# A change to a kernel

A Trainium2 kernel in Tile for eight cores. Each change is traced through the code before it is run; then its result is given, and at the end why.

## The inputs

From the reference program:

~~~python
kernel_name = 'mk_adj_ffn_d1_adj_r2_a4f6fe'
~~~

The reference program's inputs, by name, type and shape, before any split over the cores:

~~~text
x: bfloat16 [32, 256, 128]
adj: bfloat16 [256, 256]
L0_gnn_W1: bfloat16 [256, 128]
L0_gnn_b1: bfloat16 [256]
L0_gnn_g1: bfloat16 [256]
L0_gnn_be1: bfloat16 [256]
L0_gnn_W2: bfloat16 [128, 256]
L0_gnn_b2: bfloat16 [128]
L0_gnn_g2: bfloat16 [128]
L0_gnn_be2: bfloat16 [128]
L0_ffn_Wg: bfloat16 [128, 8]
L0_ffn_bg: bfloat16 [8]
L0_ffn_W1: bfloat16 [8, 128, 256]
L0_ffn_b1: bfloat16 [8, 256]
L0_ffn_W2: bfloat16 [8, 256, 128]
L0_ffn_b2: bfloat16 [8, 128]
~~~

## The kernel

This version passes the check below. Lines that stand in the diff are not repeated here, as marked.

~~~python
import concourse.bass as bass
import concourse.tile as tile
from concourse import mybir
from concourse.replica_groups import (
    PhysicalAddress,
    logical_to_physical_core_id,
    get_dma_mask_from_physical,
)
ACT = mybir.ActivationFunctionType
ALU = mybir.AluOpType
AX = mybir.AxisListType
F32 = mybir.dt.float32
BF16 = mybir.dt.bfloat16
PE = mybir.EngineType.PE
ACTE = mybir.EngineType.Activation
DVE = mybir.EngineType.DVE
POOL = mybir.EngineType.Pool
SP = mybir.EngineType.SP
EPS = 1e-5
E, D, H, P = 8, 128, 256, 128
def input_shard_spec():
    return {"x": (("core_a", "core_b", "hbm"), None, None)}
def kernel(tc: tile.TileContext, ins: dict, outs: list) -> None:
    nc = tc.nc
    out = outs[0]
    x = ins["x"]
    groups = [list(range(8))]
    GT = ((0, 1), (2, 3, 4, 5), (6, 7))
    with (
        tc.sbuf_pool(name="const", bufs=1) as cp,
        tc.sbuf_pool(name="work", bufs=1) as wp,
        tc.sbuf_pool(name="hbuf", bufs=5) as hp,
        tc.psum_pool(name="pacc", bufs=1) as pa,
    ):
        a_sb = cp.tile([P, 2, 256], BF16, name="a_sb")
        nc.scalar.dma_start(out=a_sb[:], in_=ins["adj"].rearrange("(p c) m -> p c m", c=2))
        x_sb = cp.tile([P, 8, D], BF16, name="x_sb")
        xh = [x_sb[:, 4 * h:4 * h + 4] for h in range(2)]
        for hf in range(2):
            nc.sync.dma_start(
                out=xh[hf].rearrange("p (b c) d -> p b c d", c=2),
# ... lines 42 to 63 stand in the diff
        nc.sync.dma_start(out=fb2[:], in_=ins["L0_ffn_b2"][:, :])
# ... lines 65 to 71 stand in the diff
                rank = arm.logical % 8
                if rank == 0:
                    cc.wait_entry_barrier(synchronizes=[g[:] for g in gout])
                    for g in range(3):
                        bs = sorted({t // 2 for t in GT[g]})
                        for j, b in enumerate(bs):
                            nc.sync.dma_start(out=ov[:, 0, b], in_=o_sb[g][:, j * 256:(j + 1) * 256])
                        cc.wait_inc(cc.sems[g], 7 * 8, acquire=[gout[g][:, 1:]])
                        for j, b in enumerate(bs):
                            nc.sync.dma_start(out=ov[:, 1:, b], in_=gout[g][:, 1:, j * 256:(j + 1) * 256])
                else:
                    tgt = logical_to_physical_core_id(arm.logical - rank, arm.node_id_4)
                    pa0 = PhysicalAddress.from_phys(tgt, node_id=arm.node_id_4)
                    mask = get_dma_mask_from_physical(arm.pa.phys, tgt)
                    if bin(mask).count("1") == 16:
                        mask = mask & (0xFF00 if rank % 2 else 0x00FF)
                    assert bin(mask).count("1") == 8
                    for g in range(3):
                        cc.remote_dma(
# ... lines 91 to 98 stand in the diff
    nc.vector.memset(ones_bf[:], 1.0)
    eps_t = cp.tile([P, 1], F32, name="eps_t")
    nc.vector.memset(eps_t[:], EPS)
    junk1 = cp.tile([P, 1], F32, name="junk1")
    nc.scalar.activation(junk1[:], eps_t[:], ACT.Abs_reciprocal_sqrt)
    ident_f = cp.tile([P, P], F32, name="ident_f")
    nc.gpsimd.affine_select(out=ident_f[:], in_=ones[:], pattern=[[-1, P]], compare_op=ALU.is_equal, fill=0.0, base=0, channel_multiplier=1)
    ident = cp.tile([P, P], BF16, name="ident")
# ... lines 107 to 114 stand in the diff
        nc.vector.memset(z[:], 0.0)
    def rowsel(K, name):
# ... lines 117 to 149 stand in the diff
        o = GT[g].index(t)
        nc.tensor.matmul(x1p[g][:, o:o + n], lhsT=ident[:], rhs=src, start=True, stop=False, skip_group_check=True)
    with tc.psum_pool(name="p1", bufs=1) as pp:
        def sm(shape, dt, name):
            return pp.tile(shape, dt, name=name, tag="s", bufs=1)
        def hb(shape, dt, name):
# ... lines 156 to 162 stand in the diff
        def bns(h, i):
            nc.vector.bn_stats(out=lns[h][:, i], in_=xh[h][:, i])
# ... lines 165 to 171 stand in the diff
        ajunk = wp.tile([P, 512], BF16, name="ajunk")
        for c in range(2):
            nc.scalar.activation(ajunk[:, 256 * c:256 * c + 256], a_sb[:, c], ACT.Identity, accum_out=rs[:, c:c + 1])
# ... lines 175 to 199 stand in the diff
        for c in range(2):
            for c2 in range(2):
# ... lines 202 to 271 stand in the diff
                nc.vector.tensor_scalar(out=v[:, k:k + 1], in0=ps[:, k:k + 1], scalar1=ps[:, k:k + 1], scalar2=ps[:, n + k:n + k + 1], op0=ALU.mult, op1=ALU.subtract)
            r = wp.tile([P, n], F32, name=name + "r")
            nc.scalar.activation(r[:], v[:], ACT.Abs_reciprocal_sqrt, bias=eps_t[:, 0:1], scale=-1.0)
            gm = wp.tile([P, n], F32, name=name + "g")
            nc.vector.tensor_tensor(out=gm[:], in0=ps[:, 0:n], in1=gam, op=ALU.mult)
            return r, gm
        ps_g1 = sm([P, 4], F32, "ps_g1")
        nc.tensor.matmul(ps_g1[:], lhsT=gat1[:], rhs=sel1[:], start=True, stop=True)
        r1, gm1 = bn_head(ps_g1, 2, gb[:, 0:2], "b1")
        sc1 = wp.tile([P, 2], F32, name="sc1")
        t0 = wp.tile([P, 1], F32, name="t0")
        nt1 = wp.tile([P, 1], F32, name="nt1")
        nc.vector.scalar_tensor_tensor(out=t0[:], in0=r1[:, 0:1], scalar=gm1[:, 0:1], in1=gb[:, 2:3], op0=ALU.mult, op1=ALU.subtract, reverse1=True)
        nc.vector.tensor_mul(sc1[:], r1[:], gb[:, 0:2])
        nc.vector.scalar_tensor_tensor(out=nt1[:], in0=r1[:, 1:2], scalar=gm1[:, 1:2], in1=gb[:, 3:4], op0=ALU.mult, op1=ALU.subtract)
        rl = [[wp.tile([P, 512], BF16, name=f"rl{k}{q}") for q in range(2)] for k in range(2)]
        nc.scalar.activation(rl[0][0][:], ps_h[0][0][:], ACT.Relu, bias=t0[:], scale=sc1[:, 0:1])
# ... lines 289 to 295 stand in the diff
                nc.tensor.matmul(ps_o[q][:], lhsT=gwt[:, 2 + k], rhs=rl[k][q][:], start=(k == 0), stop=(k == 1))
        so = wp.tile([P, 6], F32, name="so")
        nc.vector.bn_stats(out=so[:], in_=ps_o[0][:])
        nc.scalar.activation(ajunk[:], ps_o[1][:], ACT.Square, accum_out=u_c[:, 3:4])
        nc.vector.bn_aggr(out=u_c[:, 0:2], in_=so[:])
        nc.vector.scalar_tensor_tensor(out=u_c[:, 1:2], in0=u_c[:, 0:1], scalar=u_c[:, 0:1], in1=u_c[:, 1:2], op0=ALU.mult, op1=ALU.add)
# ... lines 302 to 319 stand in the diff
        nc.vector.scalar_tensor_tensor(out=t2[:], in0=r2[:], scalar=gm2[:], in1=gb[:, 5:6], op0=ALU.mult, op1=ALU.subtract, reverse1=True)
        nc.vector.tensor_mul(sc2[:], r2[:], gb[:, 4:5])
        yT = [wp.tile([P, 256], BF16, name=f"yT{i}") for i in range(4)]
        def ymake(i):
            src = ps_o[i // 2][:, (i % 2) * 256:(i % 2) * 256 + 256]
            if i < 2:
                nc.scalar.activation(yT[i][:], src, ACT.Identity, bias=t2[:], scale=sc2[:])
            else:
                nc.vector.tensor_scalar(out=yT[i][:], in0=src, scalar1=sc2[:], scalar2=t2[:], op0=ALU.mult, op1=ALU.add)
# ... lines 329 to 334 stand in the diff
        def st_bn(g, lo, hi):
            for i in range(lo, hi):
                nc.vector.bn_stats(out=ln2[g][:, i], in_=x1p[g][:, i])
        def st_ag(g):
            for i in range(len(GT[g])):
                nc.vector.bn_aggr(out=mv2[g][:, i], in_=ln2[g][:, i])
        ymake(0)
        ymake(2)
        yadd(0)
        ymake(1)
        st_bn(0, 0, 2)
        st_ag(0)
        yadd(2)
        yadd(1)
        nc.scalar.activation(rs2[0][:], mv2[0][:, :, 1], ACT.Abs_reciprocal_sqrt, bias=eps_t[:, 0:1])
        ymake(3)
        yadd(3)
    with tc.psum_pool(name="p2", bufs=1, reuse_waits="tile") as pp:
        def sm(shape, dt, name):
            return pp.tile(shape, dt, name=name, tag="t", bufs=1)
        xT = [wp.tile([P, len(g) * P], BF16, name=f"xT{i}") for i, g in enumerate(GT)]
        maskT = [wp.tile([E, len(g) * P], BF16, name=f"maskT{i}") for i, g in enumerate(GT)]
        mbc = [wp.tile([P, E, len(g) * P], BF16, name=f"mbc{i}") for i, g in enumerate(GT)]
        def rs_pool(g):
# ... lines 359 to 384 stand in the diff
            for i in range(n):
                nc.tensor.transpose(ps_m[:, i], msk[g][:, i], ident[:])
            nc.vector.tensor_copy(maskT[g][:].rearrange("p (i f) -> p i f", i=n), ps_m[:])
        def mask_dma(g, es):
# ... lines 389 to 399 stand in the diff
        steps = []
# ... lines 401 to 407 stand in the diff
            n = 512 // len(es)
            pv = ps1[:].rearrange("p a f -> p (a f)").rearrange("p (j k n) -> p j k n", k=2, n=n)
# ... lines 410 to 422 stand in the diff
                in1=m.unsqueeze(2).to_broadcast([P, len(es), 2, n]), op=ALU.mult)
            hms[s] = hm[:].rearrange("p (j k n) -> p j k n", k=2, n=n)
        def down(s):
            g, es = steps[s]
            for i in range(len(GT[g])):
# ... lines 428 to 483 stand in the diff
~~~

## The check

Each version is built for the chip and then run in the instruction-level simulator with its race detector on. The run must end, and the outputs must be finite and agree with the reference within bounds. A version can fail by a data race, a semaphore race, a deadlock, NaN or inf, wrong values, a read of memory that it has not written, or a refusal by the build. The simulator fills memory that was never written with NaN and refuses most reads of bytes that still belong to an earlier tile. Tile gives a tile its slot at its first write; tiles of one tag take their slots in the order in which the code first writes them, while other ready work may be reordered; a deadlock over slots is found when the kernel is built.

## Change 1, to the kernel above

~~~diff
--- before.py
+++ after.py
@@ -42,22 +42,23 @@
                 in_=x[2 * hf:2 * hf + 2].rearrange("b (p c) d -> p b c d", c=2),
             )
         gw1 = cp.tile([P, 2, D], BF16, name="gw1")
-        nc.scalar.dma_start(out=gw1[:], in_=ins["L0_gnn_W1"].rearrange("(k h) d -> h k d", k=2))
+        nc.sync.dma_start(out=gw1[:], in_=ins["L0_gnn_W1"].rearrange("(k h) d -> h k d", k=2))
         gw2 = cp.tile([P, H], BF16, name="gw2")
-        nc.scalar.dma_start(out=gw2[:], in_=ins["L0_gnn_W2"][:, :])
+        nc.sync.dma_start(out=gw2[:], in_=ins["L0_gnn_W2"][:, :])
         grow = cp.tile([6, P], BF16, name="grow")
         nc.sync.dma_start(out=grow[0:2], in_=ins["L0_gnn_g1"].rearrange("(k h) -> k h", k=2))
         nc.sync.dma_start(out=grow[2:4], in_=ins["L0_gnn_be1"].rearrange("(k h) -> k h", k=2))
         nc.sync.dma_start(out=grow[4:5], in_=ins["L0_gnn_g2"].rearrange("(o d) -> o d", o=1))
         nc.sync.dma_start(out=grow[5:6], in_=ins["L0_gnn_be2"].rearrange("(o d) -> o d", o=1))
-        NW = E * H + E
         w1v = ins["L0_ffn_W1"].rearrange("e d h -> d e h")
-        fw1 = cp.tile([P, NW], BF16, name="fw1")
-        nc.sync.dma_start(out=fw1[:, 0:E * H].rearrange("d (e h) -> d e h", e=E), in_=w1v)
-        nc.sync.dma_start(out=fw1[:, E * H:], in_=ins["L0_ffn_Wg"][:, :])
-        fr0 = cp.tile([P, NW], BF16, name="fr0")
-        nc.sync.dma_start(out=fr0[:, 0:E * H].rearrange("d (e h) -> d e h", e=E), in_=w1v[0:1].to_broadcast([P, E, H]))
-        nc.sync.dma_start(out=fr0[:, E * H:], in_=ins["L0_ffn_Wg"][0:1, :].to_broadcast([P, E]))
+        wg = cp.tile([P, E], BF16, name="wg")
+        nc.sync.dma_start(out=wg[:], in_=ins["L0_ffn_Wg"][:, :])
+        fw1 = cp.tile([P, E * H], BF16, name="fw1")
+        nc.sync.dma_start(out=fw1[:].rearrange("d (e h) -> d e h", e=E), in_=w1v)
+        fr0 = cp.tile([P, E * H], BF16, name="fr0")
+        nc.sync.dma_start(out=fr0[:].rearrange("d (e h) -> d e h", e=E), in_=w1v[0:1].to_broadcast([P, E, H]))
+        bgb = cp.tile([P, E], BF16, name="bgb")
+        nc.sync.dma_start(out=bgb[:], in_=ins["L0_ffn_bg"].rearrange("(o e) -> o e", o=1).to_broadcast([P, E]))
         fw2 = cp.tile([P, E, 2, D], BF16, name="fw2")
         nc.sync.dma_start(out=fw2[:], in_=ins["L0_ffn_W2"].rearrange("e (k h) d -> h e k d", k=2))
         fb2 = cp.tile([E, D], BF16, name="fb2")
@@ -65,7 +66,7 @@
         o_sb = [wp.tile([P, len(g) * D], BF16, name=f"o_sb{i}") for i, g in enumerate(GT)]
         gout = [wp.tile([P, 8, len(g) * D], BF16, name=f"gout{i}") for i, g in enumerate(GT)]
         with tc.manual_schedule(engines={PE, ACTE, DVE}):
-            _body(tc, nc, ins, cp, wp, hp, pa, groups, GT, o_sb, a_sb, x_sb, xh, gw1, gw2, grow, fw1, fr0, fw2, fb2)
+            _body(tc, nc, ins, cp, wp, hp, pa, groups, GT, o_sb, a_sb, x_sb, xh, gw1, gw2, grow, wg, bgb, fw1, fr0, fw2, fb2)
         ov = out.rearrange("(r b) (p c) d -> p r b (c d)", r=8, c=2)
         with tc.collective(replica_groups=groups, shared_outs=[g[:] for g in gout], sems=3) as cc:
             for arm in tc.SwitchCoreId([POOL, SP]):
@@ -91,8 +92,7 @@
                             gout[g][:, rank], o_sb[g][:], remote_sem=cc.sems[g],
                             pid=pa0.pnc, routing_id=pa0.rid, dma_engine_mask=mask,
                         )
-def _body(tc, nc, ins, cp, wp, hp, pa, groups, GT, o_sb, a_sb, x_sb, xh, gw1, gw2, grow, fw1, fr0, fw2, fb2):
-    NW = E * H + E
+def _body(tc, nc, ins, cp, wp, hp, pa, groups, GT, o_sb, a_sb, x_sb, xh, gw1, gw2, grow, wg, bgb, fw1, fr0, fw2, fb2):
     ones = cp.tile([P, P], F32, name="ones")
     nc.vector.memset(ones[:], 1.0)
     ones_bf = cp.tile([P, P], BF16, name="ones_bf")
@@ -107,8 +107,8 @@
     nc.gpsimd.affine_select(out=ident[:], in_=ones_bf[:], pattern=[[-1, P]], compare_op=ALU.is_equal, fill=0.0, base=0, channel_multiplier=1)
     mhalf = cp.tile([P, 4], F32, name="mhalf")
     nc.vector.memset(mhalf[:], -0.5)
-    st_c = wp.tile([P, 6], F32, name="st_c")
-    sg = wp.tile([P, 6], F32, name="sg")
+    st_c = wp.tile([P, 8], F32, name="st_c")
+    sg = wp.tile([P, 8], F32, name="sg")
     u_c = wp.tile([P, 4], F32, name="u_c")
     rsum = wp.tile([P, 2, 4], F32, name="rsum")
     for z in (st_c, sg, u_c, rsum):
@@ -117,33 +117,40 @@
         t = cp.tile([8 * K, K], F32, name=name)
         nc.vector.tensor_reduce(out=t[:], in_=ident_f[0:8 * K, 0:8 * K].rearrange("p (r j) -> p j r", j=K), axis=AX.X, op=ALU.add)
         return t
-    s6 = rowsel(6, "s6")
-    sel1 = cp.tile([48, 4], F32, name="sel1")
+    s8 = rowsel(8, "s8")
+    sel1 = cp.tile([64, 4], F32, name="sel1")
     s4 = rowsel(4, "s4")
     sel2 = cp.tile([32, 2], F32, name="sel2")
-    s2 = wp.tile([48, 2], F32, name="s2")
-    nc.vector.tensor_add(s2[:], s6[:, 0:4:2], s6[:, 1:4:2])
-    nc.vector.tensor_scalar_mul(sel1[:, 1:4:2], s6[:, 4:6], 0.125)
+    s2 = wp.tile([64, 2], F32, name="s2")
+    nc.vector.tensor_reduce(out=s2[:, 0:1], in_=s8[:, 0:4], axis=AX.X, op=ALU.add)
+    nc.vector.tensor_reduce(out=s2[:, 1:2], in_=s8[:, 4:6], axis=AX.X, op=ALU.add)
+    nc.vector.tensor_scalar_mul(sel1[:, 1:4:2], s8[:, 6:8], 0.125)
     nc.vector.tensor_scalar_mul(s4[:, 0:2], s4[:, 0:2], 1.0 / 16)
     nc.vector.tensor_scalar_mul(sel1[:, 0:4:2], s2[:], 1.0 / 8192)
     nc.vector.scalar_tensor_tensor(out=sel2[:], in0=s4[:, 2:4], scalar=1.0 / 8192, in1=s4[:, 0:2], op0=ALU.mult, op1=ALU.add)
+    cm = cp.tile([P, P], BF16, name="cm")
+    nc.gpsimd.tensor_scalar(out=cm[:], in0=ident_f[:], scalar1=1.0 / P, scalar2=None, op0=ALU.subtract)
     esel = cp.tile([E, E, P], BF16, name="esel")
-    nc.vector.tensor_copy(esel[:], ident_f[0:E, 0:E].unsqueeze(2).to_broadcast([E, E, P]))
+    nc.gpsimd.tensor_copy(esel[:], ident_f[0:E, 0:E].unsqueeze(2).to_broadcast([E, E, P]))
     xn2 = [wp.tile([P, len(g), D], BF16, name=f"xn2_{i}") for i, g in enumerate(GT)]
     for t in xn2:
         nc.gpsimd.memset(t[:, :, 0:1], 1.0)
-    st1 = wp.tile([6, P], F32, name="st1")
-    gat1 = wp.tile([48, P], F32, name="gat1")
+    st1 = wp.tile([8, P], F32, name="st1")
+    gat1 = wp.tile([64, P], F32, name="gat1")
     st2 = wp.tile([4, P], F32, name="st2")
     gat2 = wp.tile([32, P], F32, name="gat2")
-    x1p = [pa.tile([P, len(g), D], F32, name=f"x1p{i}") for i, g in enumerate(GT)]
+    x1p = [pa.tile([P, len(g), D], F32, name=f"x1p{i}")[:] for i, g in enumerate(GT[:2])]
+    x1z = pa.tile([P, 2 * D + 8 * E], F32, name="x1z")
+    x1p.append(x1z[:, 0:2 * D].rearrange("p (t d) -> p t d", t=2))
+    zps = x1z[:, 2 * D:].rearrange("p (t e) -> p t e", t=8)
     def tok(t):
         for g, ts in enumerate(GT):
             if t in ts:
                 return x1p[g][:, ts.index(t)]
-    def warm(n):
+    def warm(n, cols=512, dst=None):
+        dst = x1p[1].rearrange("p t d -> p (t d)") if dst is None else dst
         for _ in range(n):
-            nc.tensor.matmul(x1p[2][:].rearrange("p t d -> p (t d)"), lhsT=ones_bf[:], rhs=ones_bf[:].unsqueeze(1).to_broadcast([P, 2, P]), start=True, stop=True, skip_group_check=True)
+            nc.tensor.matmul(dst[:, 0:cols], lhsT=ones_bf[:], rhs=ones_bf[:].unsqueeze(1).to_broadcast([P, cols // P, P]), start=True, stop=True, skip_group_check=True)
     def resid(t, n):
         src = x_sb[:, t:t + n]
         g = [i for i, ts in enumerate(GT) if t in ts][0]
@@ -156,7 +163,6 @@
             return pp.tile(shape, dt, name=name, tag="h", bufs=4)
         mv = [wp.tile([P, 4, 2], F32, name=f"mv{h}") for h in range(2)]
         rstd = [wp.tile([P, 4], F32, name=f"rstd{h}") for h in range(2)]
-        rd = [wp.tile([P, 2, 2], F32, name=f"rd{h}") for h in range(2)]
         nm = [wp.tile([P, 4], F32, name=f"nm{h}") for h in range(2)]
         xs = [[wp.tile([P, D], BF16, name=f"xs{h}_{i}") for i in range(4)] for h in range(2)]
         lns = [wp.tile([P, 4, 6], F32, name=f"lns{h}") for h in range(2)]
@@ -165,7 +171,16 @@
         def bna(h):
             for i in range(4):
                 nc.vector.bn_aggr(out=mv[h][:, i], in_=lns[h][:, i])
-        warm(8)
+        def ln1_scale(h):
+            nc.scalar.activation(rstd[h][:], mv[h][:, :, 1], ACT.Abs_reciprocal_sqrt, bias=eps_t[:, 0:1])
+            nc.vector.scalar_tensor_tensor(out=nm[h][:], in0=mv[h][:, :, 0], scalar=-1.0, in1=rstd[h][:], op0=ALU.mult, op1=ALU.mult)
+        def ln1_tile(h, i, act):
+            sc = rstd[h][:, i:i + 1]
+            if act:
+                nc.scalar.activation(xs[h][i][:], xh[h][:, i], ACT.Identity, bias=nm[h][:, i:i + 1], scale=sc)
+            else:
+                nc.vector.tensor_scalar(out=xs[h][i][:], in0=xh[h][:, i], scalar1=mv[h][:, i, 0:1], scalar2=sc, op0=ALU.subtract, op1=ALU.mult)
+        warm(7)
         a0 = wp.tile([P, 2, 256], BF16, name="a0")
         nc.gpsimd.affine_select(out=a0[:], in_=a_sb[:], pattern=[[1, 2], [-1, 256]], compare_op=ALU.not_equal, fill=0.0, base=0, channel_multiplier=2)
         rs = wp.tile([P, 2], F32, name="rs")
@@ -175,25 +190,35 @@
         for i in range(4):
             bns(0, i)
         bna(0)
-        nc.scalar.activation(rstd[0][:], mv[0][:, :, 1], ACT.Abs_reciprocal_sqrt, bias=eps_t[:, 0:1])
+        bns(1, 0)
+        ln1_scale(0)
         ps_cs = sm([P, 2], F32, "ps_cs")
         av = a0[:].rearrange("p c (q k) -> p c k q", k=2)
         for c in range(2):
             for c2 in range(2):
                 nc.tensor.matmul(ps_cs[:, c:c + 1], lhsT=av[:, c2, c], rhs=ones_bf[:, 0:1], start=(c2 == 0), stop=(c2 == 1))
-        bns(1, 0)
         deg = wp.tile([P, 2], F32, name="deg")
         nc.vector.tensor_add(deg[:], rs[:], ps_cs[:])
         dinv = wp.tile([P, 2], F32, name="dinv")
         nc.scalar.activation(dinv[:], deg[:], ACT.Abs_reciprocal_sqrt, bias=ones[:, 0:1])
+        ln1_tile(0, 0, False)
+        ln1_tile(0, 3, True)
         bns(1, 1)
-        bns(1, 2)
         dd = [wp.tile([P, P], BF16, name=f"dd{c}") for c in range(2)]
         for c in range(2):
             nc.vector.tensor_scalar(out=dd[c][:], in0=ident[:], scalar1=dinv[:, c:c + 1], scalar2=None, op0=ALU.mult)
+        ln1_tile(0, 1, False)
+        bns(1, 2)
         bns(1, 3)
         bna(1)
-        nc.scalar.activation(rstd[1][:], mv[1][:, :, 1], ACT.Abs_reciprocal_sqrt, bias=eps_t[:, 0:1])
+        ps_w = sm([P, 4, P], BF16, "ps_w")
+        for k in range(2):
+            nc.tensor.transpose(ps_w[:, k], gw1[:, k], ident[:])
+            nc.tensor.transpose(ps_w[:, 2 + k], gw2[:, k * P:(k + 1) * P], ident[:])
+        gwt = wp.tile([P, 4, P], BF16, name="gwt")
+        nc.scalar.copy(gwt[:], ps_w[:])
+        gwf = wp.tile([P, 4, P], F32, name="gwf")
+        nc.gpsimd.tensor_copy(gwf[:], gwt[:])
         aw = a_sb[:].rearrange("p c (q k) -> p c k q", k=2)
         ps_at = [hb([P, 2, P], F32, f"ps_at{c}") for c in range(2)]
         at = [wp.tile([P, 256], BF16, name=f"at{c}") for c in range(2)]
@@ -202,70 +227,51 @@
                 nc.tensor.matmul(ps_at[c][:, c2], lhsT=aw[:, c2, c], rhs=dd[c2][:], start=True, stop=(c2 != c))
                 if c2 == c:
                     nc.tensor.matmul(ps_at[c][:, c2], lhsT=ident[:], rhs=dd[c2][:], start=False, stop=True)
-        for c in range(2):
-            nc.scalar.copy(at[c][:].rearrange("p (k q) -> p k q", k=2), ps_at[c][:])
-        def ln1_scale(h):
-            nc.vector.tensor_mul(rd[h][:], rstd[h][:].rearrange("p (b c) -> p b c", c=2), dinv[:].unsqueeze(1).to_broadcast([P, 2, 2]))
-            nc.vector.scalar_tensor_tensor(out=nm[h][:], in0=mv[h][:, :, 0], scalar=-1.0, in1=rd[h][:].rearrange("p b c -> p (b c)"), op0=ALU.mult, op1=ALU.mult)
-        def ln1_tile(h, i, act):
-            sc = rd[h][:].rearrange("p b c -> p (b c)")[:, i:i + 1]
-            if act:
-                nc.scalar.activation(xs[h][i][:], xh[h][:, i], ACT.Identity, bias=nm[h][:, i:i + 1], scale=sc)
-            else:
-                nc.vector.tensor_scalar(out=xs[h][i][:], in0=xh[h][:, i], scalar1=mv[h][:, i, 0:1], scalar2=sc, op0=ALU.subtract, op1=ALU.mult)
-        ln1_scale(0)
-        ln1_tile(0, 0, False)
-        ln1_tile(0, 1, False)
-        ln1_tile(0, 3, True)
+            nc.scalar.activation(at[c][:].rearrange("p (k q) -> p k q", k=2), ps_at[c][:], ACT.Identity, scale=dinv[:, c:c + 1])
         ln1_tile(0, 2, False)
         ln1_scale(1)
         ln1_tile(1, 0, False)
+        ln1_tile(1, 3, True)
         ln1_tile(1, 1, False)
-        ln1_tile(1, 3, True)
         ln1_tile(1, 2, False)
-        ps_w = sm([P, 4, P], BF16, "ps_w")
-        for k in range(2):
-            nc.tensor.transpose(ps_w[:, k], gw1[:, k], ident[:])
-            nc.tensor.transpose(ps_w[:, 2 + k], gw2[:, k * P:(k + 1) * P], ident[:])
-        gwt = wp.tile([P, 4, P], BF16, name="gwt")
-        nc.scalar.copy(gwt[:], ps_w[:])
-        gwf = wp.tile([P, 4, P], F32, name="gwf")
-        nc.gpsimd.tensor_copy(gwf[:], gwt[:])
-        ps_agg = [hb([P, 2, 256], F32, f"ps_agg{h}") for h in range(2)]
-        for h in range(2):
-            for b in range(2):
-                for c in range(2):
-                    nc.tensor.matmul(ps_agg[h][:, b], lhsT=xs[h][2 * b + c][:], rhs=at[c][:], start=(c == 0), stop=(c == 1))
-        aggT = [wp.tile([P, 512], BF16, name=f"aggT{h}") for h in range(2)]
-        nc.scalar.activation(aggT[0][:], ps_agg[0][:].rearrange("p b n -> p (b n)"), ACT.Identity, accum_out=sg[:, 0:1])
-        nc.vector.tensor_scalar(out=aggT[1][:], in0=ps_agg[1][:].rearrange("p b n -> p (b n)"), scalar1=1.0, scalar2=0.0, op0=ALU.mult, op1=ALU.add, accum_out=sg[:, 1:2])
+        ps_gw = sm([P, 14], F32, "ps_gw")
+        nc.tensor.matmul(ps_gw[:, 0:6], lhsT=grow[:], rhs=ident[0:6, 0:6], start=True, stop=True)
+        nc.tensor.matmul(ps_gw[:, 6:14], lhsT=cm[:], rhs=wg[:], start=True, stop=True)
+        aggT = wp.tile([P, 4, 256], BF16, name="aggT")
+        gb = wp.tile([P, 14], F32, name="gb")
+        for b in range(4):
+            ps_agg = hb([P, 256], F32, f"ps_agg{b}")
+            for c in range(2):
+                nc.tensor.matmul(ps_agg[:], lhsT=xs[b // 2][2 * (b % 2) + c][:], rhs=at[c][:], start=(c == 0), stop=(c == 1))
+            if b % 2 == 0:
+                nc.scalar.activation(aggT[:, b], ps_agg[:], ACT.Identity, accum_out=sg[:, b:b + 1])
+            else:
+                nc.vector.tensor_scalar(out=aggT[:, b], in0=ps_agg[:], scalar1=1.0, scalar2=0.0, op0=ALU.mult, op1=ALU.add, accum_out=sg[:, b:b + 1])
+        nc.vector.tensor_copy(gb[:], ps_gw[:])
         ps_h = [[None, None], [None, None]]
         s12 = wp.tile([P, 2, 6], F32, name="s12")
         for q in range(2):
             for k in (1, 0):
                 ps_h[k][q] = hb([P, 512], F32, f"ps_h{k}{q}")
-                nc.tensor.matmul(ps_h[k][q][:], lhsT=gwt[:, k], rhs=aggT[q][:], start=True, stop=True)
-            nc.scalar.activation(ajunk[:], ps_h[0][q][:], ACT.Square, accum_out=st_c[:, 2 + q:3 + q])
+                nc.tensor.matmul(ps_h[k][q][:], lhsT=gwt[:, k], rhs=aggT[:, 2 * q:2 * q + 2].rearrange("p b n -> p (b n)"), start=True, stop=True)
+            nc.scalar.activation(ajunk[:], ps_h[0][q][:], ACT.Square, accum_out=st_c[:, 4 + q:5 + q])
             nc.vector.bn_stats(out=s12[:, q], in_=ps_h[1][q][:])
-        nc.vector.bn_aggr(out=st_c[:, 4:6], in_=s12[:].rearrange("p a s -> p (a s)"))
-        nc.vector.scalar_tensor_tensor(out=st_c[:, 5:6], in0=st_c[:, 4:5], scalar=st_c[:, 4:5], in1=st_c[:, 5:6], op0=ALU.mult, op1=ALU.add)
-        ps_s1 = sm([6, P], F32, "ps_s1")
+        nc.vector.bn_aggr(out=st_c[:, 6:8], in_=s12[:].rearrange("p a s -> p (a s)"))
+        nc.vector.scalar_tensor_tensor(out=st_c[:, 7:8], in0=st_c[:, 6:7], scalar=st_c[:, 6:7], in1=st_c[:, 7:8], op0=ALU.mult, op1=ALU.add)
+        ps_s1 = sm([8, P], F32, "ps_s1")
         nc.tensor.matmul(ps_s1[:], lhsT=sg[:], rhs=gwf[:, 0], start=True, stop=False)
-        warm(2)
+        warm(4, 256)
         nc.tensor.matmul(ps_s1[:], lhsT=st_c[:], rhs=ident_f[:], start=False, stop=True)
         nc.vector.tensor_copy(st1[:], ps_s1[:])
         with tc.collective(replica_groups=groups, shared_outs=[gat1[:]], sems=1) as cc:
             inc = cc.remote_dma_broadcast_einops(gat1[:], st1[:], remote_sem=cc.sems[0], repeat="R p f -> S (R p) f")
             cc.wait_inc(cc.sems[0], inc, acquire=[gat1[:]])
-        ps_g = sm([P, 6], F32, "ps_g")
-        nc.tensor.matmul(ps_g[:], lhsT=grow[:], rhs=ident[0:6, 0:6], start=True, stop=True)
-        gb = wp.tile([P, 6], F32, name="gb")
-        nc.vector.tensor_copy(gb[:], ps_g[:])
-        resid(0, 2)
-        resid(2, 4)
-        fw1p = wp.tile([P, NW], BF16, name="fw1p")
+        fw1p = wp.tile([P, E * H], BF16, name="fw1p")
+        wgc = wp.tile([P, 2 * E], BF16, name="wgc")
+        nc.vector.tensor_copy(wgc[:, 0:E], gb[:, 6:14])
+        nc.vector.tensor_tensor(out=wgc[:, E:], in0=gb[:, 6:14], in1=wgc[:, 0:E], op=ALU.subtract)
         nc.vector.tensor_tensor(out=fw1p[:, 0:1024], in0=fw1[:, 0:1024], in1=fr0[:, 0:1024], op=ALU.subtract)
-        warm(2)
+        warm(4)
         def bn_head(ps, n, gam, name):
             v = wp.tile([P, n], F32, name=name + "v")
             for k in range(n):
@@ -289,7 +295,7 @@
         nc.vector.tensor_scalar(out=rl[1][0][:], in0=ps_h[1][0][:], scalar1=sc1[:, 1:2], scalar2=nt1[:], op0=ALU.mult, op1=ALU.max)
         nc.scalar.activation(rl[0][1][:], ps_h[0][1][:], ACT.Relu, bias=t0[:], scale=sc1[:, 0:1], accum_out=rsum[:, 0, 2:3])
         nc.vector.scalar_tensor_tensor(out=rl[1][1][:], in0=ps_h[1][1][:], scalar=sc1[:, 1:2], in1=nt1[:].to_broadcast([P, 512]), op0=ALU.mult, op1=ALU.max, accum_out=rsum[:, 1, 2:3])
-        warm(3)
+        warm(6)
         ps_o = [hb([P, 512], F32, f"ps_o{q}") for q in range(2)]
         for q in range(2):
             for k in range(2):
@@ -302,18 +308,31 @@
         ps_s2 = sm([4, P], F32, "ps_s2")
         for k in range(2):
             nc.tensor.matmul(ps_s2[:], lhsT=rsum[:, k], rhs=gwf[:, 2 + k], start=(k == 0), stop=False)
+        warm(1, 256)
         nc.tensor.matmul(ps_s2[:], lhsT=u_c[:], rhs=ident_f[:], start=False, stop=True)
         nc.vector.tensor_copy(st2[:], ps_s2[:])
         with tc.collective(replica_groups=groups, shared_outs=[gat2[:]], sems=1) as cc:
             inc = cc.remote_dma_broadcast_einops(gat2[:], st2[:], remote_sem=cc.sems[0], repeat="R p f -> S (R p) f")
             cc.wait_inc(cc.sems[0], inc, acquire=[gat2[:]])
-        nc.vector.tensor_tensor(out=fw1p[:, 1024:NW], in0=fw1[:, 1024:NW], in1=fr0[:, 1024:NW], op=ALU.subtract)
-        nc.sync.dma_start(out=fw1p[0:1, 0:E * H], in_=ins["L0_ffn_b1"].rearrange("(o e) h -> o (e h)", o=1))
-        nc.sync.dma_start(out=fw1p[0:1, E * H:], in_=ins["L0_ffn_bg"].rearrange("(o e) -> o e", o=1))
-        warm(5)
+        nc.vector.tensor_tensor(out=fw1p[:, 1024:], in0=fw1[:, 1024:], in1=fr0[:, 1024:], op=ALU.subtract)
+        nc.sync.dma_start(out=fw1p[0:1, :], in_=ins["L0_ffn_b1"].rearrange("(o e) h -> o (e h)", o=1))
+        xTr = [wp.tile([P, 4, P], BF16, name=f"xTr{h}") for h in range(2)]
+        for h in range(2):
+            ps_xt = hb([P, 4, P], BF16, f"ps_xt{h}")
+            for i in range(4):
+                nc.tensor.transpose(ps_xt[:, i], xh[h][:, i], ident[:])
+            nc.scalar.copy(xTr[h][:], ps_xt[:])
+        resid(0, 2)
         resid(6, 2)
+        def zadd(t, lhsT):
+            for j in range(2):
+                nc.tensor.matmul(zps[:, t], lhsT=lhsT, rhs=wgc[:, j * E:(j + 1) * E], start=False, stop=False, skip_group_check=True)
+        for t in range(8):
+            zadd(t, xTr[t // 4][:, t % 4])
         ps_g2 = sm([P, 2], F32, "ps_g2")
         nc.tensor.matmul(ps_g2[:], lhsT=gat2[:], rhs=sel2[:], start=True, stop=True)
+        warm(4, 256)
+        resid(2, 4)
         r2, gm2 = bn_head(ps_g2, 1, gb[:, 4:5], "b2")
         sc2 = wp.tile([P, 1], F32, name="sc2")
         t2 = wp.tile([P, 1], F32, name="t2")
@@ -329,6 +348,8 @@
         def yadd(i):
             for c in range(2):
                 nc.tensor.matmul(tok(2 * i + c), lhsT=yT[i][:, c * P:(c + 1) * P], rhs=ident[:], start=False, stop=False, skip_group_check=True)
+            for c in range(2):
+                zadd(2 * i + c, yT[i][:, c * P:(c + 1) * P])
         mv2 = [wp.tile([P, len(g), 2], F32, name=f"mv2_{i}") for i, g in enumerate(GT)]
         rs2 = [wp.tile([P, len(g)], F32, name=f"rs2_{i}") for i, g in enumerate(GT)]
         ln2 = [wp.tile([P, len(g), 6], F32, name=f"ln2_{i}") for i, g in enumerate(GT)]
@@ -359,26 +380,22 @@
             ve = wp.tile([P, len(GT[g])], F32, name=f"ve{g}")
             nc.vector.tensor_scalar_add(ve[:], mv2[g][:, :, 1], EPS)
             nc.gpsimd.tensor_tensor(out=rs2[g][:], in0=ve[:], in1=mhalf[:, 0:len(GT[g])], op=ALU.pow)
-        def ln2_apply(g):
-            n = len(GT[g])
-            ps_x = sm([P, n, P], BF16, f"ps_x{g}")
-            for i in range(n):
-                nc.vector.tensor_scalar(out=xn2[g][:, i, 1:], in0=x1p[g][:, i, 1:], scalar1=mv2[g][:, i, 0:1], scalar2=rs2[g][:, i:i + 1], op0=ALU.subtract, op1=ALU.mult)
-                nc.tensor.transpose(ps_x[:, i], xn2[g][:, i], ident[:])
-            nc.vector.tensor_copy(xT[g][:].rearrange("p (i f) -> p i f", i=n), ps_x[:])
-        sc_ps, msk = {}, {}
-        def gate_mm(g):
-            n = len(GT[g])
-            sc_ps[g] = sm([P, n, E], F32, f"ps_gt{g}")
-            for i in range(n):
-                nc.tensor.matmul(sc_ps[g][:, i], lhsT=xT[g][:, i * P:(i + 1) * P], rhs=fw1p[:, E * H:], start=True, stop=True)
+        msk, top, sco = {}, {}, {}
+        zs = wp.tile([P, 8, E], F32, name="zs")
+        def gate_score(g, part):
+            n, t = len(GT[g]), GT[g][0]
+            if part == 0:
+                sco[g] = wp.tile([P, n, E], F32, name=f"sco{g}")
+                nc.vector.tensor_tensor(out=sco[g][:], in0=zs[:, t:t + n], in1=rs2[g][:].unsqueeze(2).to_broadcast([P, n, E]), op=ALU.mult)
+            else:
+                nc.vector.tensor_tensor(out=sco[g][:], in0=sco[g][:], in1=bgb[:].unsqueeze(1).to_broadcast([P, n, E]), op=ALU.add)
         def gate_top(g):
             n = len(GT[g])
-            top = wp.tile([P, n, 8], F32, name=f"top{g}")
+            top[g] = wp.tile([P, n, 8], F32, name=f"top{g}")
             msk[g] = wp.tile([P, n, E], BF16, name=f"mask{g}")
             for i in range(n):
-                nc.vector.max(out=top[:, i], in_=sc_ps[g][:, i])
-            nc.vector.tensor_tensor(out=msk[g][:], in0=sc_ps[g][:], in1=top[:, :, 1:2].to_broadcast([P, n, E]), op=ALU.is_ge)
+                nc.vector.max(out=top[g][:, i], in_=sco[g][:, i])
+            nc.vector.tensor_tensor(out=msk[g][:], in0=sco[g][:], in1=top[g][:, :, 1:2].to_broadcast([P, n, E]), op=ALU.is_ge)
         def gate_T(g):
             n = len(GT[g])
             ps_m = sm([E, n, P], BF16, f"ps_m{g}")
@@ -389,11 +406,12 @@
             n = len(GT[g]) * P
             for e in es:
                 nc.sync.dma_start(out=mbc[g][:, e], in_=maskT[g][e:e + 1, :].unsqueeze(1).to_broadcast([1, P, n]))
-        def mask_pe(g, e):
-            ps_b = sm([P, 2, 256], F32, f"ps_b{g}{e}")
-            for j in range(2):
+        def mask_pe(g, e, n):
+            w = len(GT[g]) * P
+            ps_b = sm([P, n, w], F32, f"ps_b{g}{e}")
+            for j in range(n):
                 nc.tensor.matmul(ps_b[:, j], lhsT=esel[:, e + j], rhs=maskT[g][:], start=True, stop=True)
-            nc.vector.tensor_copy(mbc[g][:, e:e + 2], ps_b[:])
+            nc.scalar.copy(mbc[g][:, e:e + n], ps_b[:])
         def bias2(g):
             for i in range(len(GT[g])):
                 nc.tensor.matmul(x1p[g][:, i], lhsT=maskT[g][:, i * P:(i + 1) * P], rhs=fb2[:], start=False, stop=False, skip_group_check=True)
@@ -401,7 +419,7 @@
         for g, ts in enumerate(GT):
             w = 1 if len(ts) == 4 else 2
             steps += [(g, tuple(range(e, e + w))) for e in range(0, E, w)]
-        hgs, hms = {}, {}
+        hgs, hms, pss, xcp = {}, {}, {}, []
         def up(s):
             g, es = steps[s]
             ps1 = pp.tile([P, 2, 512], F32, name=f"ps1_{s}", tag="b", bufs=2)
@@ -410,13 +428,11 @@
             for j, e in enumerate(es):
                 for k in range(2):
                     nc.tensor.matmul(pv[:, j, k], lhsT=fw1p[:, e * H + k * P:e * H + (k + 1) * P], rhs=xT[g][:], start=True, stop=True)
-            hg = hp.tile([P, 1024], BF16, name="hg", tag="hg")
-            nc.scalar.activation(hg[:], ps1[:].rearrange("p a f -> p (a f)"), ACT.Gelu)
-            hgs[s] = hg
+            pss[s] = ps1
         def mul(s):
             g, es = steps[s]
             n = 512 // len(es)
-            hm = hp.tile([P, 1024], BF16, name="hm", tag="hm")
+            hm = hp.tile([P, 1024], BF16, name="hm", tag="hm", bufs=4)
             m = mbc[g][:, es[0]:es[-1] + 1]
             nc.vector.tensor_tensor(
                 out=hm[:].rearrange("p (j k n) -> p j k n", k=2, n=n), in0=hgs[s][:].rearrange("p (j k n) -> p j k n", k=2, n=n),
@@ -428,56 +444,92 @@
                 for j, e in enumerate(es):
                     for k in range(2):
                         nc.tensor.matmul(x1p[g][:, i], lhsT=hms[s][:, j, k, i * P:(i + 1) * P], rhs=fw2[:, e, k], start=False, stop=(e == E - 1 and k == 1), skip_group_check=True)
-        ln2_apply(0)
-        gate_mm(0)
+        def ln2_norm(g, i):
+            nc.vector.tensor_scalar(out=xn2[g][:, i, 1:], in0=x1p[g][:, i, 1:], scalar1=mv2[g][:, i, 0:1], scalar2=rs2[g][:, i:i + 1], op0=ALU.subtract, op1=ALU.mult)
+        def ln2_T(g, eng):
+            n = len(GT[g])
+            ps_x = sm([P, n, P], BF16, f"ps_x{g}")
+            for i in range(n):
+                nc.tensor.transpose(ps_x[:, i], xn2[g][:, i], ident[:])
+            eng(xT[g][:].rearrange("p (i f) -> p i f", i=n), ps_x[:])
+        def gelu(s):
+            g, es = steps[s]
+            hg = hp.tile([P, 1024], BF16, name="hg", tag="hg", bufs=7)
+            nc.scalar.activation(hg[:], pss[s][:].rearrange("p a f -> p (a f)"), ACT.Gelu)
+            hgs[s] = hg
+        def evac(g):
+            nc.scalar.copy(o_sb[g][:], x1p[g].rearrange("p t d -> p (t d)"))
+        vcopy, acopy = nc.vector.tensor_copy, nc.scalar.copy
+        ln2_norm(0, 0)
+        ln2_norm(0, 1)
+        ln2_T(0, lambda o, i: xcp.append((o, i)))
+        nc.vector.tensor_copy(zs[:], zps)
+        gate_score(0, 0)
+        vcopy(*xcp.pop())
+        gate_score(0, 1)
+        gate_top(0)
         up(0)
+        gelu(0)
         st_bn(1, 0, 2)
-        gate_top(0)
+        gate_T(0)
+        mask_dma(0, range(4, E))
+        up(1)
+        mask_pe(0, 0, 2)
+        gelu(1)
         st_bn(1, 2, 4)
-        gate_T(0)
-        mask_dma(0, range(4, 8))
         st_ag(1)
         rs_pool(1)
-        mask_pe(0, 0)
-        up(1)
-        mask_pe(0, 2)
+        mask_pe(0, 2, 2)
+        up(2)
+        gelu(2)
         bias2(0)
         mul(0)
-        ln2_apply(1)
-        up(2)
         down(0)
-        gate_mm(1)
-        mul(1)
-        gate_top(1)
-        up(3)
-        down(1)
-        gate_T(1)
-        mask_dma(1, range(E))
-        bias2(1)
-        mul(2)
-        up(4)
-        down(2)
         st_bn(2, 0, 2)
         st_ag(2)
         rs_pool(2)
+        up(3)
+        gelu(3)
+        gate_score(1, 0)
+        ln2_norm(1, 0)
+        gate_score(1, 1)
+        ln2_norm(1, 1)
+        gate_top(1)
+        ln2_norm(1, 2)
+        ln2_norm(1, 3)
+        gate_T(1)
+        mask_dma(1, range(1, E))
+        mul(1)
+        ln2_T(1, acopy)
+        down(1)
+        up(4)
+        gelu(4)
+        mask_pe(1, 0, 1)
+        mul(2)
+        down(2)
+        up(5)
+        gelu(5)
+        bias2(1)
         mul(3)
-        up(5)
         down(3)
-        nc.vector.tensor_copy(o_sb[0][:], x1p[0][:].rearrange("p t d -> p (t d)"))
-        ln2_apply(2)
-        gate_mm(2)
+        evac(0)
+        gate_score(2, 0)
+        ln2_norm(2, 0)
+        gate_score(2, 1)
+        ln2_norm(2, 1)
+        gate_top(2)
         for s in range(4, 16):
             mul(s)
-            if s == 4:
-                gate_top(2)
+            down(s)
             if s + 2 < 16:
                 up(s + 2)
-            down(s)
+                gelu(s + 2)
+            if s == 4:
+                ln2_T(2, vcopy)
             if s == 5:
                 gate_T(2)
                 mask_dma(2, range(E))
             if s == 6:
                 bias2(2)
-            if s == 11:
-                nc.vector.tensor_copy(o_sb[1][:], x1p[1][:].rearrange("p t d -> p (t d)"))
-        nc.scalar.copy(o_sb[2][:], x1p[2][:].rearrange("p t d -> p (t d)"))
+        evac(1)
+        nc.scalar.copy(o_sb[2][:], x1p[2].rearrange("p t d -> p (t d)"))
~~~

### Trace

1. The hunks in order.
 - Loads: `gw1` and `gw2` move to the sync queue. `wg`, `fw1`, `fr0` and `bgb` are split out of the old NW-wide tiles.
 - `_body` takes `wg, bgb`, and `NW` goes.
 - Statistics: `st_c` and `sg` become [P, 8], `st1` [8, P], `gat1` and `sel1` 64 rows. `cm` is new, and `esel` moves to gpsimd.
 - PSUM: `x1p[2]` becomes columns 0:256 of `x1z`, with `zps` in columns 256:320. `warm` now targets `x1p[1]`.
 - LN1: `rd` goes, and `dinv` is applied in the copy to `at`. Tags "s" and "h" are reordered.
 - Aggregation: four `ps_agg` tiles, one `aggT`, and `ps_gw` [P, 14].
 - Collective windows: `wgc`, `xTr`, `ps_xt` and `zadd`. The `resid` calls move.
 - p2: the gate comes from `zs`, `gelu` is split from `up`, `mask_pe` gets a count, and the order is rewritten.

2. Loads. Does anything still use the old extra columns? `fw1p` is now [P, 2048]; it is subtracted over 0:1024 and 1024:, then row 0 is overwritten by the `L0_ffn_b1` DMA. The gate no longer reads `fw1p[:, E * H:]`; `wg` and `bgb` are written by their own DMAs. `NW`, `rd`, `s6` and `ps_g` have no remaining printed use.

3. Do the wider statistics select the right rows? `ps_s1` rows 0..3 are `sg` times `gwf[:, 0]`, the sums of h for k=0, one per batch. `st_c` columns 0:4 and `sg` columns 4:8 stay zero from the memset. Rows 4 and 5 are the sums of squares for k=0; rows 6 and 7 hold the mean and second moment for k=1.
 `s2[:, 0:1]` sums `s8[:, 0:4]` and `s2[:, 1:2]` sums `s8[:, 4:6]`, both over 8192 = 8 cores × 1024 columns. `sel1[:, 0:4:2]` gets them; `sel1[:, 1:4:2]` gets rows 6 and 7 times 0.125. The columns read mean k0, mean k1, second moment k0, second moment k1, as `bn_head(ps_g1, 2, ...)` expects in `ps[:, k]` and `ps[:, n + k]`. `rowsel(8)` indexes 64 rows as (r j), matching `"R p f -> S (R p) f"`.

4. Is the adjacency still normalised on both sides? `ps_at[c][:, c2]` contracts `aw[:, c2, c]` with `dd[c2]`, so its free index carries the destination `dinv` and its partition m is node 2m+c. `scale=dinv[:, c:c + 1]` gives the other factor. Formerly `rd` put that same factor on `xs`, so it is moved, not lost. `nm` is now minus mean times `rstd`, consistent with `sc = rstd`.

5. Tag "s", one slot: ps_cs, ps_w, ps_gw, ps_s1, ps_g1, ps_s2, ps_g2. `ps_w` waits for the `deg` addition. DVE reaches `deg` after `nm[0]`, which waits on ACT's `rstd[0]`, and ACT issues that before `dinv`. `ps_gw` waits for `gwt`, on ACT ahead of the `at` activations. `ps_s1` waits for `nc.vector.tensor_copy(gb[:], ps_gw[:])`, on DVE ahead of the `bn_stats` of `ps_h`. No wait points backwards.

6. Tag "h", four slots: at0, at1, agg0..3, h10, h00, h11, h01, o0, o1, xt0, xt1. agg2 and agg3 need the `at` reads, which precede. h10 needs agg0's ACT read; h01 needs agg3's DVE read, placed before the `bn_stats`. When xt0 is written, o0 and o1 are still live until `ymake`, but the other two slots held `ps_h` tiles whose last readers are the `rl` instructions, already ahead of `ps_o`. Two slots serve the two `ps_xt` tiles, so this closes. The total is 3 + 1 + 4 = 8 banks; in p2 it is 3 + 1 + 4 = 8.

7. `zps` is never given start=True. Does it add onto stale data? PE order is `resid(6, 2)` and then `for t in range(8): zadd(...)`. The PSUM page of the Trainium skill states that a first matmul clears the bits of the whole 2 KiB bank over the quadrants it writes; `resid` writes 128 partitions. So `zadd(0)`, j=0, overwrites `zps[:, 0]` and j=1 adds; t=4 and t=7 likewise, each in its own 8 columns.
 Does a later start=True hit that bank? `warm` now writes `x1p[1]`, and `resid(2, 4)` and `resid(0, 2)` go to other banks. Nothing clears it again. `x1z` uses 320 of 512 fp32 columns.

8. Can `warm` spoil `x1p[1]`? The last one, `warm(4, 256)` after `ps_g2`, precedes `resid(2, 4)`, whose start=True overwrites all 512 columns. No later warm is printed. Shapes: cols 512 gives rhs [P, 4, P], and 256 gives [P, 2, P].

9. Are the gate values right? `cm` is I − 1/128; 127/128 and 1/128 are exact in bf16. `ps_gw[:, 6:14]` is therefore Wg with its column mean removed. `wgc` holds a bf16 high part and remainder. `zps[:, t]` sums the transposed x tile and the `yT` slice, the very operands that build `tok(t)`, so `zs * rs2 + bgb` equals LN(x1) @ Wg + bg. `GT` is contiguous from 0, 2 and 6, so `zs[:, t:t + n]` matches. The second start=True in `ps_gw` clears only bits; columns 0:6 keep their data.

10. Operand rules: `ps_xt` is bf16 from bf16 transposes, 128 columns each, even and aligned. The gpsimd additions `cm` and `esel` touch SBUF only. `bgb` is bf16 beside fp32 on VectorE, which converts streams. Both `acopy` and `vcopy` may read PSUM. Each VectorE instruction has at most one PSUM tensor.

11. p2, tag "t": ps_x0, ps_m0, ps_b00, ps_b02, ps_m1, ps_x1, ps_b10, ps_x2, ps_m2. The `ps_x0` copy is deferred through `xcp`. DVE runs `zs`, `gate_score(0, 0)`, then `vcopy(*xcp.pop())`, none waiting on PE work after the transposes. `up(0)` follows with `xT[0]` written. `ps_m1` waits for the ACT copy of ps_b02, before `gelu(2)`. `ps_x1` waits for the `maskT[1]` copy, before `mul(1)`. `acopy` follows `gelu(3)` and precedes `gelu(4)`, which needs `up(4)`, which needs it: forward order.

12. Slots of "b": `up(2)` waits for `gelu(0)`, `up(5)` for `gelu(3)`, and `up(15)` at s=13 for `gelu(13)`; all are issued earlier on ACT. `hg` has 7 and at most a few are pending; `hm` has 4, each freed by the `down` right after its `mul`. `evac(0)` on ACT waits for `down(3)`, which needs `gelu(3)` only.

13. Mask coverage: g=0 gets e 4..7 by DMA and 0..3 by two `mask_pe`. g=1 gets 1..7 by DMA and 0 by `mask_pe(1, 0, 1)` with [P, 1, 512], one bank. g=2 gets all 8 by DMA. `bias2` precedes the first `down` with stop at e=7 for each group. `xT[2]` is copied at s=4, before `up(12)` at s=10.

14. Do the zs read and later writes to its bank collide? The copy comes after `yadd(3)`, and the next PE write there is `bias2(2)` at s=6. Both sit in one tensor, which the dependency tracking orders.

15. Weighing: no fault was followed to a failure. The riskiest access is `zadd` into `zps` with no start of its own, closed by `resid(6, 2)` issued before it into the same bank. Remaining doubt lies in builder checks that the printed lines do not show. The forecast is that the version passes.

Verdict before the run: it passes the check (chance of passing: 80 in 100).

### Result

The version passed the check.

## Why change 1 passed

A near version read memory that it had not written, or went out of bounds:

~~~text
concourse.bass_interp.WorkerFailure: Worker process crashed during simulation: 1 (exit code 1), 2 (exit code 1), 3 (exit code 1), 4 (exit code 1), 5 (exit code 1), 6 (exit code 1), 7 (exit code 1), 8 (exit code 1)
Worker 1 raised RuntimeError: Attempt to read data for psum tensor ps_gw_286 (id: 8) accessed memory that's potentially conflicting with
- ps_w_258 (line 161, id: 5)
(The other workers' errors are in this exception's `raised`, and on stderr.)
~~~

From that version to this one:

~~~diff
--- before.py
+++ after.py
@@ -235,9 +235,9 @@
         ln1_tile(1, 1, False)
         ln1_tile(1, 2, False)
-        ps_gw = sm([P, 16], F32, "ps_gw")
+        ps_gw = sm([P, 14], F32, "ps_gw")
         nc.tensor.matmul(ps_gw[:, 0:6], lhsT=grow[:], rhs=ident[0:6, 0:6], start=True, stop=True)
-        nc.tensor.matmul(ps_gw[:, 8:16], lhsT=cm[:], rhs=wg[:], start=True, stop=True)
+        nc.tensor.matmul(ps_gw[:, 6:14], lhsT=cm[:], rhs=wg[:], start=True, stop=True)
         aggT = wp.tile([P, 4, 256], BF16, name="aggT")
-        gb = wp.tile([P, 16], F32, name="gb")
+        gb = wp.tile([P, 14], F32, name="gb")
         for b in range(4):
             ps_agg = hb([P, 256], F32, f"ps_agg{b}")
@@ -269,6 +269,6 @@
         fw1p = wp.tile([P, E * H], BF16, name="fw1p")
         wgc = wp.tile([P, 2 * E], BF16, name="wgc")
-        nc.vector.tensor_copy(wgc[:, 0:E], gb[:, 8:16])
-        nc.vector.tensor_tensor(out=wgc[:, E:], in0=gb[:, 8:16], in1=wgc[:, 0:E], op=ALU.subtract)
+        nc.vector.tensor_copy(wgc[:, 0:E], gb[:, 6:14])
+        nc.vector.tensor_tensor(out=wgc[:, E:], in0=gb[:, 6:14], in1=wgc[:, 0:E], op=ALU.subtract)
         nc.vector.tensor_tensor(out=fw1p[:, 0:1024], in0=fw1[:, 0:1024], in1=fr0[:, 0:1024], op=ALU.subtract)
         warm(4)
~~~

The easiest place to break is the packed tile in the single-slot tag "s". `ps_gw` takes the slot that `ps_w`, a [P, 4, P] BF16 tile, held before it, and its only reader, `nc.vector.tensor_copy(gb[:], ps_gw[:])`, reads every column.

What keeps it right is that the two matmuls tile the 14 columns without a gap: `ps_gw[:, 0:6]` takes 6 and `ps_gw[:, 6:14]` takes 8.

The near version had `sm([P, 16], F32, "ps_gw")` and wrote 0:6 and `8:16`. Columns 6 and 7, bytes 24 to 31 of each partition, were never written under that name. `ps_w` covered 1024 bytes per partition, so those bytes still counted as its data. The message names this pair, `ps_gw_286` and `ps_w_258`. It does not name the reading instruction, but `ps_gw` is new with this change, and the diffs show one read of it, the copy to `gb`.

The deciding rule comes from the check's text and the message: most reads of bytes that still belong to an earlier tile are refused, and the near version's read of `ps_gw` was one of them. The second matmul's `start=True` does no harm, since the PSUM page of the Trainium skill says it clears bits, not data.

On a chip. No chip run of this version is shown, and a pass in the simulator leaves that open.

The trace in hindsight. The forecast was right. Step 9 came nearest: it names columns 0:6 and `ps_gw[:, 6:14]`, but asks only about values and `start=True`, never whether the full-tile copy to `gb` reads only written columns.

Step 12 has two false phrases. "each freed by the `down` right after its `mul`": `ln2_T(1, acopy)` stands between `mul(1)` and `down(1)`. "which needs `gelu(3)` only": `down(3)` reads `hms[3]`, so it also needs `mul(3)` and its `mbc[0]` mask. Every one of these waits is still on work that the code issues earlier, so no deadlock follows.

Step 15 ranks `zadd` riskiest; the failing neighbour points to `ps_gw`. The pass settles its doubt about builder checks.

To carry over. When several matmuls pack their results into one PSUM tile of a reused slot and one copy reads the whole tile, add up the written column ranges and check that they cover the tile's width without a gap, even where the gap's values are never used.
